# GAT phase: the edge-metadata load is split into a source-index load and a later target-index load

A Trainium2 kernel in raw Bass, reviewed for correctness before it was run.

## The reference

~~~python
import numpy as np
import jax
import jax.numpy as jnp
def _softmax(x, axis=-1):
    return jax.nn.softmax(x, axis=axis)
def _gelu(x):
    return jax.nn.gelu(x, approximate=True)
def _silu(x):
    return jax.nn.silu(x)
def _sigmoid(x):
    return jax.nn.sigmoid(x)
def _layernorm(x, axis=-1, eps=1e-05):
    m = jnp.mean(x, axis=axis, keepdims=True)
    v = jnp.var(x, axis=axis, keepdims=True)
    return (x - m) / jnp.sqrt(v + eps)
def _scatter_add(tgt, idx, src, axis=0):
    return tgt.at[idx].add(src)
def _segment_sum(src, seg, n):
    return jax.ops.segment_sum(src, seg, n)
kernel_name = 'mk_gnn_resnorm_d2_gnn_r8_48f0ff'
def setup_inputs(seed: int=0):
    np.random.seed(seed)
    _w = jnp.asarray
    def _rec_inputs():
        import jax
        import jax.numpy as jnp
        _gk = jax.random.key(seed)
        x = -0.000202 + 1 * jax.random.normal(jax.random.fold_in(_gk, 1), (6250, 128), jnp.float32)
        _s = jax.random.randint(jax.random.fold_in(_gk, 2), (100000,), 0, 6250, jnp.int32)
        _d = jax.random.randint(jax.random.fold_in(_gk, 3), (100000,), 0, 6250, jnp.int32)
        _loop = jnp.arange(6250, dtype=jnp.int32)
        src = jnp.concatenate([_s, _d, _loop])
        dst = jnp.concatenate([_d, _s, _loop])
        _o = jnp.argsort(dst, stable=True)
        src = src[_o]
        dst = dst[_o]
        edge_attr_64 = -7.08334e-05 + 0.999895 * jax.random.normal(jax.random.fold_in(_gk, 12), (206250, 64), jnp.float32)
        return (x, src, dst, edge_attr_64)
    x, src, dst, edge_attr_64 = _rec_inputs()
    def _L0_gnn_setup():
        import jax, jax.numpy as jnp
        import numpy as np
        N_NODES = 6250
        N_EDGES = 75000
        IN_DIM = 128
        EDGE_DIM = 64
        OUT_DIM = 128
        AVG_D_LOG = 2.5
        EPS = 1e-05
        POST_IN = (4 * 3 + 1) * IN_DIM
        key = jax.random.key(seed)
        ks = jax.random.split(key, 10)
        node_feat = jax.random.normal(ks[0], (N_NODES, IN_DIM), dtype=jnp.float32)
        edge_feat = jax.random.normal(ks[1], (N_EDGES, EDGE_DIM), dtype=jnp.float32)
        src = jax.random.randint(ks[2], (N_EDGES,), 0, N_NODES, dtype=jnp.int32)
        dst = jax.random.randint(ks[3], (N_EDGES,), 0, N_NODES, dtype=jnp.int32)
        pre_in = 2 * IN_DIM + EDGE_DIM
        W_pre = jax.random.normal(ks[4], (pre_in, IN_DIM), dtype=jnp.float32) / np.sqrt(pre_in)
        b_pre = jnp.zeros((IN_DIM,), dtype=jnp.float32)
        W_post1 = jax.random.normal(ks[5], (POST_IN, OUT_DIM), dtype=jnp.float32) / np.sqrt(POST_IN)
        b_post1 = jnp.zeros((OUT_DIM,), dtype=jnp.float32)
        W_post2 = jax.random.normal(ks[6], (OUT_DIM, OUT_DIM), dtype=jnp.float32) / np.sqrt(OUT_DIM)
        b_post2 = jnp.zeros((OUT_DIM,), dtype=jnp.float32)
        return {'node_feat': node_feat, 'edge_feat': edge_feat, 'src': src, 'dst': dst, 'W_pre': W_pre, 'b_pre': b_pre, 'W_post1': W_post1, 'b_post1': b_post1, 'W_post2': W_post2, 'b_post2': b_post2}
    _L0_gnn_all = _L0_gnn_setup()
    _L0_gnn_in = {k: v for k, v in _L0_gnn_all.items() if k in ('W_pre', 'b_pre', 'W_post1', 'b_post1', 'W_post2', 'b_post2')}
    del _L0_gnn_all
    def _L1_gnn_setup():
        import jax, jax.numpy as jnp
        import numpy as np
        N = 6250
        IN_DIM = 128
        OUT_DIM = 128
        HEADS = 2
        EPS = 1e-05
        NEG_SLOPE = 0.2
        def _add_self_loops(edge_index, num_nodes):
            loop = jnp.arange(num_nodes, dtype=edge_index.dtype)
            src = jnp.concatenate([edge_index[0], loop])
            dst = jnp.concatenate([edge_index[1], loop])
            return (src, dst)
        def _layernorm(h, gamma, beta):
            mu = jnp.mean(h, axis=-1, keepdims=True)
            var = jnp.mean(jnp.square(h - mu), axis=-1, keepdims=True)
            return (h - mu) * jax.lax.rsqrt(var + EPS) * gamma + beta
        def _silu(h):
            return h * jax.nn.sigmoid(h)
        def _gcn_conv(x, src, dst, W, b, num_nodes):
            h = x @ W
            deg = jnp.zeros((num_nodes,), h.dtype).at[dst].add(1.0)
            dinv = jnp.where(deg > 0, jax.lax.rsqrt(jnp.maximum(deg, 1.0)), 0.0)
            norm = dinv[src] * dinv[dst]
            msg = h[src] * norm[:, None]
            out = jnp.zeros((num_nodes, h.shape[1]), h.dtype).at[dst].add(msg)
            return out + b
        def _gat_conv(x, src, dst, W, att_src, att_dst, b, num_nodes, heads):
            C = W.shape[1] // heads
            h = (x @ W).reshape(num_nodes, heads, C)
            a_src = jnp.sum(h * att_src, axis=-1)
            a_dst = jnp.sum(h * att_dst, axis=-1)
            e = a_src[src] + a_dst[dst]
            e = jnp.where(e > 0, e, NEG_SLOPE * e)
            m = jax.ops.segment_max(e, dst, num_segments=num_nodes)
            ex = jnp.exp(e - m[dst])
            den = jax.ops.segment_sum(ex, dst, num_segments=num_nodes)
            alpha = ex / den[dst]
            msg = h[src] * alpha[:, :, None]
            out = jnp.zeros((num_nodes, heads, C), h.dtype).at[dst].add(msg)
            return jnp.mean(out, axis=1) + b
        key = jax.random.key(seed)
        ks = jax.random.split(key, 9)
        x = jax.random.normal(ks[0], (N, IN_DIM), dtype=jnp.float32)
        edge_index = jax.random.randint(ks[1], (2, 100000), 0, N, dtype=jnp.int64)
        s = 1.0 / np.sqrt(IN_DIM)
        gcn_w = jax.random.uniform(ks[2], (IN_DIM, OUT_DIM), jnp.float32, -s, s)
        gcn_b = jnp.zeros((OUT_DIM,), jnp.float32)
        so = 1.0 / np.sqrt(OUT_DIM)
        gat_w = jax.random.uniform(ks[3], (OUT_DIM, HEADS * OUT_DIM), jnp.float32, -so, so)
        att_src = jax.random.uniform(ks[4], (HEADS, OUT_DIM), jnp.float32, -so, so)
        att_dst = jax.random.uniform(ks[5], (HEADS, OUT_DIM), jnp.float32, -so, so)
        gat_b = jnp.zeros((OUT_DIM,), jnp.float32)
        ln_gamma = jnp.ones((OUT_DIM,), jnp.float32)
        ln_beta = jnp.zeros((OUT_DIM,), jnp.float32)
        return dict(x=x, edge_index=edge_index, gcn_w=gcn_w, gcn_b=gcn_b, gat_w=gat_w, att_src=att_src, att_dst=att_dst, gat_b=gat_b, ln_gamma=ln_gamma, ln_beta=ln_beta)
    _L1_gnn_all = _L1_gnn_setup()
    _L1_gnn_in = {k: v for k, v in _L1_gnn_all.items() if k in ('gcn_w', 'gcn_b', 'gat_w', 'att_src', 'att_dst', 'gat_b', 'ln_gamma', 'ln_beta')}
    del _L1_gnn_all
    return {'x': x, 'src': src, 'dst': dst, 'edge_attr_64': edge_attr_64, 'L0_gnn_W_pre': _L0_gnn_in['W_pre'], 'L0_gnn_b_pre': _L0_gnn_in['b_pre'], 'L0_gnn_W_post1': _L0_gnn_in['W_post1'], 'L0_gnn_b_post1': _L0_gnn_in['b_post1'], 'L0_gnn_W_post2': _L0_gnn_in['W_post2'], 'L0_gnn_b_post2': _L0_gnn_in['b_post2'], 'L1_gnn_gcn_w': _L1_gnn_in['gcn_w'], 'L1_gnn_gcn_b': _L1_gnn_in['gcn_b'], 'L1_gnn_gat_w': _L1_gnn_in['gat_w'], 'L1_gnn_att_src': _L1_gnn_in['att_src'], 'L1_gnn_att_dst': _L1_gnn_in['att_dst'], 'L1_gnn_gat_b': _L1_gnn_in['gat_b'], 'L1_gnn_ln_gamma': _L1_gnn_in['ln_gamma'], 'L1_gnn_ln_beta': _L1_gnn_in['ln_beta']}
def reference(x, src, dst, edge_attr_64, L0_gnn_W_pre, L0_gnn_b_pre, L0_gnn_W_post1, L0_gnn_b_post1, L0_gnn_W_post2, L0_gnn_b_post2, L1_gnn_gcn_w, L1_gnn_gcn_b, L1_gnn_gat_w, L1_gnn_att_src, L1_gnn_att_dst, L1_gnn_gat_b, L1_gnn_ln_gamma, L1_gnn_ln_beta):
    import jax
    import jax.numpy as jnp
    def _L0_gnn_ref(node_feat, edge_feat, src, dst, W_pre, b_pre, W_post1, b_post1, W_post2, b_post2):
        import jax, jax.numpy as jnp
        import numpy as np
        N_NODES = 6250
        N_EDGES = 75000
        IN_DIM = 128
        EDGE_DIM = 64
        OUT_DIM = 128
        AVG_D_LOG = 2.5
        EPS = 1e-05
        POST_IN = (4 * 3 + 1) * IN_DIM
        N = node_feat.shape[0]
        z2 = jnp.concatenate([node_feat[src], node_feat[dst], edge_feat], axis=-1)
        e = jax.nn.relu(z2 @ W_pre + b_pre)
        deg = jax.ops.segment_sum(jnp.ones((e.shape[0],), e.dtype), dst, num_segments=N)
        safe_deg = jnp.maximum(deg, 1.0)[:, None]
        s = jax.ops.segment_sum(e, dst, num_segments=N)
        mean = s / safe_deg
        mean_sq = jax.ops.segment_sum(e * e, dst, num_segments=N) / safe_deg
        var = jax.nn.relu(mean_sq - mean * mean)
        std = jnp.sqrt(var + EPS)
        mx = jax.ops.segment_max(e, dst, num_segments=N)
        mn = jax.ops.segment_min(e, dst, num_segments=N)
        has_edges = (deg > 0)[:, None]
        mean = jnp.where(has_edges, mean, 0.0)
        mx = jnp.where(has_edges, mx, 0.0)
        mn = jnp.where(has_edges, mn, 0.0)
        std = jnp.where(has_edges, std, 0.0)
        agg = jnp.concatenate([mean, mx, mn, std], axis=-1)
        logd = jnp.log(deg + 1.0)[:, None]
        amp = agg * (logd / AVG_D_LOG)
        att = agg * jnp.where(deg[:, None] > 0, AVG_D_LOG / jnp.maximum(logd, EPS), 0.0)
        h_agg = jnp.concatenate([agg, amp, att], axis=-1)
        h = jnp.concatenate([node_feat, h_agg], axis=-1)
        h = jax.nn.relu(h @ W_post1 + b_post1)
        h = h @ W_post2 + b_post2
        return h + node_feat
    def _L1_gnn_ref(x, edge_index, gcn_w, gcn_b, gat_w, att_src, att_dst, gat_b, ln_gamma, ln_beta):
        import jax, jax.numpy as jnp
        import numpy as np
        N = 6250
        IN_DIM = 128
        OUT_DIM = 128
        HEADS = 2
        EPS = 1e-05
        NEG_SLOPE = 0.2
        def _add_self_loops(edge_index, num_nodes):
            loop = jnp.arange(num_nodes, dtype=edge_index.dtype)
            src = jnp.concatenate([edge_index[0], loop])
            dst = jnp.concatenate([edge_index[1], loop])
            return (src, dst)
        def _layernorm(h, gamma, beta):
            mu = jnp.mean(h, axis=-1, keepdims=True)
            var = jnp.mean(jnp.square(h - mu), axis=-1, keepdims=True)
            return (h - mu) * jax.lax.rsqrt(var + EPS) * gamma + beta
        def _silu(h):
            return h * jax.nn.sigmoid(h)
        def _gcn_conv(x, src, dst, W, b, num_nodes):
            h = x @ W
            deg = jnp.zeros((num_nodes,), h.dtype).at[dst].add(1.0)
            dinv = jnp.where(deg > 0, jax.lax.rsqrt(jnp.maximum(deg, 1.0)), 0.0)
            norm = dinv[src] * dinv[dst]
            msg = h[src] * norm[:, None]
            out = jnp.zeros((num_nodes, h.shape[1]), h.dtype).at[dst].add(msg)
            return out + b
        def _gat_conv(x, src, dst, W, att_src, att_dst, b, num_nodes, heads):
            C = W.shape[1] // heads
            h = (x @ W).reshape(num_nodes, heads, C)
            a_src = jnp.sum(h * att_src, axis=-1)
            a_dst = jnp.sum(h * att_dst, axis=-1)
            e = a_src[src] + a_dst[dst]
            e = jnp.where(e > 0, e, NEG_SLOPE * e)
            m = jax.ops.segment_max(e, dst, num_segments=num_nodes)
            ex = jnp.exp(e - m[dst])
            den = jax.ops.segment_sum(ex, dst, num_segments=num_nodes)
            alpha = ex / den[dst]
            msg = h[src] * alpha[:, :, None]
            out = jnp.zeros((num_nodes, heads, C), h.dtype).at[dst].add(msg)
            return jnp.mean(out, axis=1) + b
        num_nodes = x.shape[0]
        src, dst = _add_self_loops(edge_index, num_nodes)
        h = _gcn_conv(x, src, dst, gcn_w, gcn_b, num_nodes)
        h = _silu(_layernorm(h, ln_gamma, ln_beta))
        h = _gat_conv(h, src, dst, gat_w, att_src, att_dst, gat_b, num_nodes, HEADS)
        h = _silu(_layernorm(h, ln_gamma, ln_beta))
        return h
    edge_index = jnp.stack([src, dst])
    x = _layernorm(x + _L0_gnn_ref(x, edge_attr_64, src, dst, L0_gnn_W_pre, L0_gnn_b_pre, L0_gnn_W_post1, L0_gnn_b_post1, L0_gnn_W_post2, L0_gnn_b_post2), axis=-1)
    x = _layernorm(x + _L1_gnn_ref(x, edge_index, L1_gnn_gcn_w, L1_gnn_gcn_b, L1_gnn_gat_w, L1_gnn_att_src, L1_gnn_att_dst, L1_gnn_gat_b, L1_gnn_ln_gamma, L1_gnn_ln_beta), axis=-1)
    return x
_drawn_inputs = setup_inputs
def setup_inputs(seed=0):
    import zlib
    import numpy as np
    out = dict(_drawn_inputs(seed))
    spreads = {'L0_gnn_b_pre': (0.0, 0.1),
     'L0_gnn_b_post1': (0.0, 0.1),
     'L0_gnn_b_post2': (0.0, 0.1),
     'L1_gnn_gcn_b': (0.0, 0.1),
     'L1_gnn_gat_b': (0.0, 0.1),
     'L1_gnn_ln_gamma': (1.0, 0.2),
     'L1_gnn_ln_beta': (0.0, 0.1)}
    factors = {'L1_gnn_att_src': 8.0, 'L1_gnn_att_dst': 8.0}
    for name, (base, spread) in spreads.items():
        noise = np.random.default_rng([zlib.crc32(name.encode()), seed]).standard_normal(out[name].shape)
        drawn = base * np.exp(spread * noise) if base else spread * noise
        out[name] = jnp.asarray(drawn.astype(out[name].dtype))
    for name, factor in factors.items():
        out[name] = (out[name] * factor).astype(out[name].dtype)
    return out
~~~

## The kernel before

This version passed the check below.

Parts that the change does not touch are left out, as marked.

~~~python
from contextlib import ExitStack
import concourse.bass as bass
from concourse import mybir
F32 = mybir.dt.float32
BF16 = mybir.dt.bfloat16
F16 = mybir.dt.float16
I32 = mybir.dt.int32
ALU = mybir.AluOpType
ACT = mybir.ActivationFunctionType
ds = bass.ds
N = 6250
E = 206250
NP = 6400
NB = NP // 128
CH = 512
NPR = (E + 2 * CH - 1) // (2 * CH)
NCH = 2 * NPR
EP = NCH * CH
COLS = EP // 128
W = 32
WB0 = 64
TMAX = 816
TJ = (TMAX + 127) // 128
TP = TJ * 128
TK = 2 * TMAX + 24
TLESS = 64
BIG = 1.0e30
EPS = 1e-5
WD = 6
DW = 30
DB = WD * DW
ND = 23
NW = ND * DW
JB = 6
JF = 4
JN = JF + (ND - 1) * JB
RUN = 256
NR = (NW + 127) // 128
FAR = 2.0 ** 22
KW = 64 + W
GROUPS = [(g * 512, min(512, NP - g * 512)) for g in range((NP + 511) // 512)]
class Entry:
# ... lines 43 to 46 left out
    def slot(self, m):
        return self.o % m
    def uses(self, m, n=0):
        return (self.i + (self.o + m * (1 + n))) // m
    def first(self, m):
        return isinstance(self.i, int) and self.i + self.o < m
def pipeline(eng, T, U, D, stages):
    for i in range(D):
        for lag, f in stages:
# ... lines 56 to 76 left out
def build(nc, d, out, upto=99):
    with ExitStack() as top:
        def sem(name):
            return top.enter_context(nc.semaphore(name))
        def sbt(stack, name, shape, dt=F32):
            return stack.enter_context(nc.sbuf_tensor(name, shape, dt))
        def pst(stack, name, shape, dt=F32):
            return stack.enter_context(nc.psum_tensor(name, shape, dt))
        def dram(name, shape, dt=F32):
            return nc.dram_tensor(name, shape, dt).ap()
        Atab = dram("Atab", [NP, 128])
        Btab = dram("Btab", [NP, 128])
        MM = dram("MM", [2, EP], BF16)
        MD = dram("MD", [NCH, 128, 12], I32)
        DF = dram("DF", [EP])
        TBI = dram("TBI", [2 * TP], I32)
        TBF = dram("TBF", [TP], F32)
        X1D = dram("X1D", [NP, 128])
        XS = dram("XS", [NP, 128])
        RPD = dram("RPD", [NP])
        VL = dram("VL", [EP + 384, 2])
        WTD = dram("WTD", [2, NR * 128])
        TAB = dram("TAB", [NP, 130])
        ADT = dram("ADT", [NP, 2])
        DQ = dram("DQ", [3, NP])
        DEG = dram("DEG", [NP])
# ... lines 103 to 115 left out
        with ExitStack() as ph:
# ... lines 117 to 230 left out
            def _(e):
# ... lines 232 to 235 left out
                def chunks(g):
                    n = min(128, NCH - g * 128)
                    e.dma_start(mc[0:n, g % 3, :, :], d["meta"][g * 128:g * 128 + n, :, :]).then_inc(p_mc[g], 16)
                chunks(0)
                e.dma_start(dn[:, :], d["lin"][1:1 + EP].rearrange("(p t) -> p t", p=128)).then_inc(p_idx, 16)
# ... lines 241 to 244 left out
                for k in range(8):
                    e.mul(acc[:, 3 + k // 4, k % 4 * 1600:(k % 4 + 1) * 1600], ones[:, 0:1].to_broadcast([128, 1600]), 0.0).then_inc(p_z, 1)
                for b in range(NB):
                    g = b // 5
# ... lines 249 to 267 left out
            def _(e):
                ch = Chain(e, p_d)
                R = lambda k: rows[0:1, k, 0:NCH]
# ... lines 271 to 279 left out
                Q = lambda k: rows[0:1, k, 0:NPR]
# ... lines 281 to 393 left out
def wait(e, s, v):
    if not isinstance(v, int) or v > 0:
        e.wait_ge(s, v)
def keep(e, regs, j, b):
    e.reg_mov(regs[j.slot(len(regs))], b)
    return b
def kept(e, regs, j):
    return e.snap(regs[j.slot(len(regs))], min_val=0, max_val=N)
def wait_sync(e, s, v, pad):
# ... lines 403 to 410 left out
def wait_pair(e, s, j, n):
    if j.o % 2 == 0:
        e.wait_ge(s[j.slot(4) // 2], n * j.uses(4))
def base_of(e, tb, j):
    return e.value_load(tb[0:1, ds(j.at() + TMAX, 1)], min_val=0, max_val=N)
def phase_l0(nc, d, v):
    sbt, pst = v["sbt"], v["pst"]
    used = []
    def sem(name):
        used.append(nc.alloc_semaphore(name=name))
# ... lines 421 to 424 left out
    with ExitStack() as ph:
        ms = sbt(ph, "ms", [128, 4, 4], I32)
        md = sbt(ph, "md", [128, 4, 8], I32)
        ZR = sbt(ph, "ZR", [128, 4, CH])
        WB = sbt(ph, "WB", [128, 4, 128])
        dstb = tb[:, :].bitcast(F32).rearrange("p (a n) -> p a n", a=4)
        mm2 = sbt(ph, "mm2", [128, 2, 2, 2 * CH], BF16)
        G = sbt(ph, "G", [128, 4, 4, 128])
        EE = sbt(ph, "EE", [128, 4, 2, CH])
        oh = sbt(ph, "oh", [128, 4, 8, W])
        ohb = sbt(ph, "ohb", [128, 4, 4, W], BF16)
        ST = sbt(ph, "ST", [128, 2, 2, CH])
        BS = sbt(ph, "BS", [128, 2, 2, CH])
        SN = sbt(ph, "SN", [128, 2, 2, 128])
        I2 = sbt(ph, "I2", [128, 2, W])
        Z = pst(ph, "Z", [128, CH])
        ET = [pst(ph, f"ET{k}", [128, CH]) for k in range(2)]
        SS = pst(ph, "SS", [128, 512])
        SX = pst(ph, "SX", [128, 512])
        BK = [pst(ph, f"BK{k}", [128, CH]) for k in range(2)]
        TT = pst(ph, "TT", [128, 512])
# ... lines 446 to 477 left out
        U, D = 4, 8
        @blk.sync
        def _(e):
            for k in range(4):
                e.dma_start(WB[0:64, k, :], d["wpre"][256:320, :]).then_inc(l_we, 16)
            T = load_T(e, tb, 0)
            regs = [e.alloc_register(f"l_chunk{k}") for k in range(4)]
            def loads(j):
                if j.o % 2:
                    return
                o = Entry(j.i, j.o + 1)
                c = keep(e, regs, j, pair_of(e, tb, j))
                bases = base_of(e, tb, j), base_of(e, tb, o)
                k, e0, done = j.slot(4), c * CH, j.at(-2)
                r = k // 2
                two = slice(k, k + 2)
                if not j.first(4):
                    wait_sync(e, l_g[k], 64 * j.uses(4, -1), s_sync)
                    wait_sync(e, l_g[k + 1], 64 * j.uses(4, -1), s_sync)
                e.dma_start(ms[:, two, :], d["meta"][ds(c, 2), :, 0:4].rearrange("a p s -> p a s")).then_inc(l_ms[r], 16)
                if not j.first(4):
                    wait_sync(e, s_p1, done, s_sync)
                e.dma_start(ZR[0:64, two, :].rearrange("p a n -> p (a n)"), d["eft"][:, ds(e0, 2 * CH)]).then_inc(l_in[r], 16)
                for h in range(2):
                    e.dma_start(WB[64:KW, k + h, :], Btab[ds(bases[h], W), :]).then_inc(l_in[r], 16)
                if not j.first(4):
                    wait_sync(e, s_zr, done, s_sync)
                e.dma_start(dstb[64:KW, two, :].rearrange("p a n -> p (a n)"),
                            DF[ds(e0, 2 * CH)].partition_broadcast(W)).then_inc(l_db[r], 16)
            def load_dst(j):
                if j.o % 2:
                    return
                k = j.slot(4)
                c = e.snap(regs[k], min_val=0, max_val=NCH - 2)
                if not j.first(4):
                    wait_sync(e, s_oh, j.at(-2), s_sync)
                e.dma_start(md[:, k:k + 2, :], MD[ds(c, 2), :, 4:12].rearrange("a p s -> p a s")).then_inc(l_md[k // 2], 16)
            pipeline(e, T, U, D, [(0, loads), (2, load_dst)])
        @blk.gpsimd
        def _(e):
            T = load_T(e, tb, 0)
            def gather(j):
                k = j.slot(4)
                wait_pair(e, l_ms, j, 16)
                if not j.first(4):
                    wait(e, s_d2, j.at(-3))
                e.sem_inc(s_pool, 1)
                for s in range(4):
                    e.indirect_dma_start(G[:, k, s, :], None, Atab,
                                         bass.IndirectOffsetOnAxis(ap=ms[:, k, s:s + 1], axis=0)).then_inc(l_g[k], 16)
            pipeline(e, T, U, D, [(0, gather)])
        @blk.vector
        def _(e):
# ... lines 531 to 535 left out
            T = load_T(e, tb, 0)
# ... lines 537 to 541 left out
            def d2(j):
                wait(e, s_p1, j.at(1))
                wait(e, l_g[j.slot(4)], 64 * j.uses(4))
                e.tensor_tensor(EE[:, j.slot(4), 1, :], Z[:, :],
                                G[:, j.slot(4), :, :].rearrange("p s f -> p (s f)"), ALU.add).then_inc(s_d2, 1)
            def hot(j):
                k = j.slot(4)
                wait_pair(e, l_md, j, 16)
                if not j.first(4):
                    wait(e, s_p4, j.at(-3))
                e.scalar_tensor_tensor(oh[:, k, :, :], iotaW[:, 0:W].unsqueeze(1).to_broadcast([128, 8, W]),
                                       baseF[:, ds(j.at(), 1)],
                                       md[:, k, :].unsqueeze(2).to_broadcast([128, 8, W]),
                                       ALU.add, ALU.is_equal).then_inc(s_oh, 1)
            def d3(j):
                k, q = j.slot(4), j.slot(2)
                wait(e, s_p2t, j.at(1))
                wait_pair(e, l_m, j, 16)
                if not j.first(1):
                    wait(e, s_d3, j.at())
                e.tensor_tensor_scan(ST[:, q, 0, :], mm2[:, k // 2, 0, ds(k % 2 * CH, CH)], ET[q][:, :], ST[:, 1 - q, 0, CH - 1:CH],
                                     ALU.mult, ALU.max)
                e.tensor_tensor_scan(ST[:, q, 1, :], mm2[:, k // 2, 1, ds(k % 2 * CH, CH)], ET[q][:, :], ST[:, 1 - q, 1, CH - 1:CH],
                                     ALU.max, ALU.min).then_inc(s_d3, 1)
            regs = [e.alloc_register(f"l_base{k}") for k in range(4)]
            def base(j):
                keep(e, regs, j, base_of(e, tb, j))
            def d4(j, S, n, lo, turn, s_out):
                b = kept(e, regs, j)
                wait(e, s_t1, turn)
                if not j.first(1):
                    wait(e, s_out, j.at())
                a = acc[:, lo:lo + n, ds(b, W)]
# ... lines 575 to 577 left out
            def d4b(j):
                d4(j, S2v[j.slot(2)], 2, 3, j.at(3), s_d4b)
            pipeline(e, T, U, D, [(6, d4a), (8, d4b), (4, base), (2, d2), (0, d1), (3, hot), (4, d3)])
        @blk.scalar
        def _(e):
            T = load_T(e, tb, 0)
# ... lines 584 to 593 left out
            def masks(j):
# ... lines 595 to 597 left out
                r = j.slot(4) // 2
                if not j.first(4):
                    wait(e, s_d3, j.at(-2))
                    e.sem_inc(s_pad, 1)
# ... lines 602 to 610 left out
            def e1(j):
                wait(e, s_p2, j.at(1))
                if j.first(1):
                    e.wait_ge(s_i, 3)
                if not j.first(2):
                    wait(e, s_t1, j.at(-1))
                q = j.slot(2)
                p = slice(2 * q * W, (2 * q + 2) * W)
                e.copy(SN[p, q, :, :], SS[p, 0:256].rearrange("p (a n) -> p a n", a=2)).then_inc(s_e1, 1)
            def e2(j):
# ... lines 621 to 624 left out
                e.copy(SN[p, q, :, :], SX[p, 0:256].rearrange("p (a n) -> p a n", a=2)).then_inc(s_e2, 1)
            pipeline(e, T, U, D, [(5, e1), (2, a1), (2, masks), (3, half), (5, a2a), (5, a2b), (6, e2)])
        @blk.tensor
        def _(e):
            e.wait_ge(l_we, 64)
            e.wait_ge(s_i, 3)
            T = load_T(e, tb, 0)
            def p1(j):
                q, k = j.slot(2), j.slot(4)
                wait(e, s_zr, j.at(1))
                wait_pair(e, l_in, j, 48)
                if not j.first(1):
                    wait(e, s_d2, j.at())
                for s in range(4):
# ... lines 639 to 658 left out
            def turn(j):
                wait(e, s_e1, j.at(1))
                wait(e, s_e2, j.at(-1))
                if not j.first(1):
                    wait(e, s_d4a, j.at())
                wait(e, s_d4b, j.at(-2))
# ... lines 665 to 688 left out
            def p4(j):
# ... lines 690 to 695 left out
                mm.then_inc(s_p4, 1)
            pipeline(e, T, U, D, [(6, p4), (5, p3a), (5, p3b), (1, p1), (5, t1), (7, t2), (3, p2)])
    recycle(nc, used)
def steps(n, stages, before=None):
    for i in range(n + max(lag for lag, _ in stages)):
        if before is not None and i < n:
            before(i)
        for lag, f in stages:
            if 0 <= i - lag < n:
                f(i - lag)
def recycle(nc, used):
# ... lines 707 to 711 left out
    for s in used:
        nc.release_semaphore(s)
def phase_n1(nc, d, v):
    sbt, pst = v["sbt"], v["pst"]
    used = []
    def sem(name):
        used.append(nc.alloc_semaphore(name=name))
# ... lines 719 to 722 left out
    NG = len(GROUPS)
    with ExitStack() as ph:
# ... lines 725 to 746 left out
        PP = [pst(ph, f"PP{k}", [128, 512]) for k in range(3)]
        PY = pst(ph, "PY", [128, 512])
        TR = [pst(ph, f"TR{k}", [128, 512]) for k in range(2)]
        XT = pst(ph, "XT", [128, 512])
        DG = pst(ph, "DG", [128, 512])
# ... lines 752 to 787 left out
        def _(e):
# ... lines 789 to 794 left out
            e.dma_start(b2[:, :], d["b2"]).then_inc(n_w, 16)
            def load(g):
                c, n, _ = cols(g)
                if g >= 3:
# ... lines 799 to 807 left out
            def store(g):
# ... lines 809 to 813 left out
                for t, a in ((X1D, x1[:, g % 2, 0:nb, :]), (XS, acc[:, 0, c].rearrange("p (b f) -> p b f", f=128))):
                    e.dma_start(t[c, :].rearrange("(b p) f -> p b f", p=128), a).then_inc(n_o[g % 2], 16)
            steps(NG, [(0, load), (5, store)])
            e.wait_ge(n_rp, 16)
            for k in range(2):
# ... lines 819 to 1008 left out
def phase_sum(nc, d, v):
    sbt, pst = v["sbt"], v["pst"]
    used = []
    def sem(name):
        used.append(nc.alloc_semaphore(name=name))
        return used[-1]
    acc, ident, iotaW = v["acc"], v["ident"], v["iotaW"]
    XS, RPD, VL, WTD, tb, baseF = v["XS"], v["RPD"], v["VL"], v["WTD"], v["tb"], v["baseF"]
    s_sync, s_pool = v["s_sync"], v["s_pool"]
    with ExitStack() as ph:
        iotaD = sbt(ph, "iotaD", [128, WD * NB], F16)
        iotaR = sbt(ph, "iotaR", [128, RUN])
        wb = sbt(ph, "wbs", [128, NR])
        VA = sbt(ph, "VA", [128, 2, 2, NR * 128])
# ... lines 1023 to 1028 left out
        wc = sbt(ph, "wc", [128, 2, NR])
        wi = sbt(ph, "wi", [128, NR], I32)
        jt = sbt(ph, "jt", [1, 4], I32)
        jf = sbt(ph, "jf", [1, 3])
        cf = sbt(ph, "cf", [1, TMAX])
        meta = sbt(ph, "metac", [128, 4, 12], I32)
        G = sbt(ph, "Gc", [128, 4, 4, 128])
        oh = sbt(ph, "ohc", [128, 4, 4, W])
        CP = [pst(ph, f"CP{k}", [128, 512]) for k in range(2)]
        OT = [pst(ph, f"OT{k}", [128, 512]) for k in range(2)]
        S = [pst(ph, f"Sc{k}", [128, 512]) for k in range(2)]
        TV = [pst(ph, f"TV{k}", [128, 512]) for k in range(2)]
        rest = acc[:, 2:5, :].rearrange("p a n -> p (a n)")
        C = [rest[:, k * NB * DB:(k + 1) * NB * DB].rearrange("p (h n) -> p h n", h=NB) for k in range(2)]
        before = rest[:, NB * DB:NB * DB + 4 * NR * RUN]
        R = before[:, 0:2 * NR * RUN].rearrange("p (g n) -> p g n", g=NR)
        mr = before[:, 2 * NR * RUN:3 * NR * RUN].rearrange("p (g n) -> p g n", g=NR)
        vm = before[:, 3 * NR * RUN:4 * NR * RUN].rearrange("p (g n) -> p g n", g=NR)
        l_mt = [sem(f"c_mt{k}") for k in range(4)]
        l_g = [v["sem"](f"c_g{k}") for k in range(4)]
        l_r = v["sem"]("c_r")
        l_rr = sem("c_rr")
# ... lines 1051 to 1071 left out
        def entry0(e):
            return e.value_load(jt[0:1, 0:1], min_val=0, max_val=TMAX - JN - 8)
        def entries(e):
            return e.value_load(jt[0:1, 1:2], min_val=4, max_val=TMAX - JN) + JN
        def nth(e, j0, x):
            return e.bass.s_assert_within(j0 + x.at(), 0, TMAX - 1, skip_runtime_bounds_check_because="the gathered entries end by TMAX")
        def blocks(e, f):
            f(0, 0, 0, [Entry(0, o) for o in range(4, JF)])
            with e.bass.Fori(0, (ND - 1) // 2, 1, engines=bass.OrderedEngineSet([e.engine])) as i:
                for u in range(2):
                    f(i * (2 * DW) + (1 + u) * DW, (DW + u * DW) % 4, 1 + u,
                      [Entry(i * (2 * JB) + JF, u * JB + o) for o in range(JB)])
        def last_entries(e, X, f):
            with e.bass.Fori(JN, X, 4, engines=bass.OrderedEngineSet([e.engine])) as i:
                for o in range(4):
                    f(Entry(i, o))
# ... lines 1088 to 1090 left out
        def _(e):
# ... lines 1092 to 1100 left out
            j0 = entry0(e)
            def load(x):
                k = x.slot(4)
                c = e.value_load(tb[0:1, ds(nth(e, j0, x), 1)], min_val=0, max_val=NCH - 1)
                if not x.first(4):
                    wait_sync(e, l_g[k], 64 * x.uses(4, -1), s_sync)
                    wait_sync(e, s_oh, x.at(-3), s_sync)
                e.dma_start(meta[:, k, :], d["meta"][ds(c, 1), :, :].rearrange("a p s -> (a p) s")).then_inc(l_mt[k], 16)
            for o in range(4):
                load(Entry(0, o))
            e.wait_ge(s_lim, 1)
            e.dma_start(WTD.rearrange("(a k) n -> a k n", a=1), wt[:, :, :]).then_inc(l_wt, 16)
            e.wait_ge(l_wt, 16)
            e.dma_start(wc[:, :, :], WTD.rearrange("k (g p) -> p k g", p=128), allow_slow_non_contiguous=True).then_inc(l_wt, 16)
            with e.bass.Fori(4, entries(e), 4, engines=bass.OrderedEngineSet([e.engine])) as i:
                for o in range(4):
                    load(Entry(i, o))
        @blk.gpsimd
        def _(e):
# ... lines 1120 to 1125 left out
            def gather(x):
                k = x.slot(4)
                wait(e, l_mt[k], 16 * x.uses(4))
                if not x.first(4):
                    wait(e, s_mm, x.at(-3))
                e.sem_inc(s_pool, 1)
                for s in range(4):
                    e.indirect_dma_start(G[:, k, s, :], None, XS,
                                         bass.IndirectOffsetOnAxis(ap=meta[:, k, s:s + 1], axis=0)).then_inc(l_g[k], 16)
            e.wait_ge(s_jt, 1)
            X = entries(e)
# ... lines 1137 to 1139 left out
            for g in range(NR):
                e.indirect_dma_start(R[:, g, :], None, VL,
                                     bass.IndirectOffsetOnAxis(ap=wi[:, g:g + 1], axis=0)).then_inc(l_r, 16)
            gather(Entry(0, 2))
            gather(Entry(0, 3))
            with e.bass.Fori(4, X, 4, engines=bass.OrderedEngineSet([e.engine])) as i:
                for o in range(4):
                    gather(Entry(i, o))
        @blk.vector
        def _(e):
# ... lines 1150 to 1207 left out
            def onehot(x):
                k = x.slot(4)
                wait(e, l_mt[k], 16 * x.uses(4))
                if not x.first(4):
                    wait(e, s_mm, x.at(-3))
                e.scalar_tensor_tensor(oh[:, k, :, :], iotaW[:, 0:W].unsqueeze(1).to_broadcast([128, 4, W]),
                                       baseF[:, ds(nth(e, j0, x), 1)],
                                       meta[:, k, 4:8].unsqueeze(2).to_broadcast([128, 4, W]),
                                       ALU.add, ALU.is_equal).then_inc(s_oh, 1)
            def add(x):
                b = e.value_load(tb[0:1, ds(nth(e, j0, x) + TMAX, 1)], min_val=0, max_val=N)
                wait(e, s_mm, x.at(1))
                if not x.first(1):
                    wait(e, s_ad, x.at())
                a = acc[:, 1, ds(b, W)]
                e.tensor_tensor(a, a, S[x.slot(2)][:, 0:W], ALU.add).then_inc(s_ad, 1)
            def entry(x):
                onehot(x)
                if not x.first(3):
                    add(Entry(x.i, x.o - 3))
            def block(w0, k0, b, es):
# ... lines 1229 to 1288 left out
        def _(e):
            e.sem_inc(s_ap, 2)
            e.wait_ge(s_jt, 1)
            X = entries(e)
# ... lines 1293 to 1298 left out
            def gathered(x):
                k, q = x.slot(4), x.slot(2)
                wait(e, s_oh, x.at(1))
                wait(e, l_g[k], 64 * x.uses(4))
                if not x.first(2):
                    wait(e, s_ad, x.at(-1))
                for s in range(4):
                    m = e.matmul(S[q][:, 0:W], G[:, k, s, :], oh[:, k, s, :], start=(s == 0), stop=(s == 3))
                m.then_inc(s_mm, 1)
            def entry(x):
                if not x.first(2):
                    gathered(Entry(x.i, x.o - 2))
            def block(w0, k0, b, es):
# ... lines 1312 to 1346 left out
def phase_gcn(nc, d, v):
    sem, sbt, pst = v["sem"], v["sbt"], v["pst"]
    acc, ident, ones, dinv = v["acc"], v["ident"], v["ones"], v["dinv"]
    TAB, ADT = v["TAB"], v["ADT"]
    NG = len(GROUPS)
    with ExitStack() as ph:
# ... lines 1353 to 1362 left out
        Q = [pst(ph, f"Q{k}", [128, 512]) for k in range(2)]
        HT = pst(ph, "HT", [128, 512])
        AB = pst(ph, "AB", [128, 512])
        LR = [pst(ph, f"LR{k}", [128, 512]) for k in range(2)]
        PV = AB[:, 500:504]
# ... lines 1368 to 1432 left out
        def _(e):
# ... lines 1434 to 1468 left out
            def gg(g):
# ... lines 1470 to 1472 left out
                AV = AB[:, 0:4 * nb].rearrange("p (b k) -> p b k", k=4)
# ... lines 1474 to 1481 left out
                ch.raises(s_g)
            def first(g):
                f1(g)
                if g == 0:
# ... lines 1486 to 1489 left out
                    ch.raises(s_vv)
            steps(NG, [(1, f2), (0, first), (3, gg)])
        @blk.scalar
        def _(e):
            def r(g):
                nb = cols(g)[2]
                e.wait_ge(s_f1, g + 1)
                e.activation(rs[:, g % 2, 0:nb], rs[:, g % 2, 0:nb], ACT.Sqrt).then_inc(s_rs, 1)
            def h(g):
                nb, q = cols(g)[2], g % 2
                e.wait_ge(s_f2, g + 1)
                if g >= 4:
                    e.wait_ge(s_o[g % 4], 32 * (g // 4))
                    e.wait_ge(s_t, g - 3)
                e.activation(ts[:, g % 4, 0:nb, 0:128], zz[:, q, 0:nb, :], ACT.Silu).then_inc(s_h, 1)
            def c1(g):
                c, n, nb = cols(g)
                e.wait_ge(s_t, g + 1)
                for h in range(2):
                    i = e.copy(acc[:, 1 + h, c], HT[:, 0:n])
                i.then_inc(s_c1, 1)
            def scaled(g):
                _, n, _ = cols(g)
                e.wait_ge(s_ab, g + 1)
                if g >= 1:
                    e.wait_ge(s_g, g)
                for h in range(2):
                    i = e.mul(lr[0:1, h, 0:n], LR[h][0:1, 0:n], 0.2)
                i.then_inc(s_lr, 1)
            def store(g):
                c, n, nb = cols(g)
                q = g % 4
                e.wait_ge(s_g, g + 1)
                e.dma_start(TAB[c, :].rearrange("(b p) f -> p b f", p=128), ts[:, q, 0:nb, :]).then_inc(s_o[q], 16)
                e.dma_start(ADT[c, :].rearrange("(b p) f -> p b f", p=128), adt[:, q, 0:nb, :]).then_inc(s_o[q], 16)
            steps(NG, [(4, store), (2, c1), (1, h), (0, r), (3, scaled)])
            for k in range(4):
                e.wait_ge(s_o[k], 32 * len(range(k, NG, 4)))
def load_pairs(e, tb):
    return e.value_load(tb[0:1, TK + 2:TK + 3], min_val=(NCH - TLESS) // 2, max_val=(TMAX - TLESS) // 2) + TLESS // 2
def phase_gat(nc, d, v):
    sem, sbt, pst = v["sem"], v["sbt"], v["pst"]
    acc, baseF, tb, iotaW = v["acc"], v["baseF"], v["tb"], v["iotaW"]
    ident, ones, TAB, ADT = v["ident"], v["ones"], v["TAB"], v["ADT"]
    with ExitStack() as ph:
        meta = sbt(ph, "metat", [128, 4, 2, 12], I32)
        G = sbt(ph, "Gt", [128, 4, 4, 2, 130])
        ad = sbt(ph, "ad", [128, 4, 1])
        iob = sbt(ph, "iobt", [128, 2, 2, W])
        neq = sbt(ph, "neqt", [128, 2, 4, 2, W])
        M = sbt(ph, "M", [128, 2, 4, 2, W, 2])
        TE = sbt(ph, "TE", [128, 2, CH])
        EX = sbt(ph, "EX", [128, 2, CH])
        P = sbt(ph, "P", [128, 2, CH])
        US = sbt(ph, "US", [128, 2, 128])
        lt = sbt(ph, "lt", [128, 2, 3])
        ln = sbt(ph, "ln", [1, 2, 4 * W])
        df = sbt(ph, "df", [1, 2, 4 * W])
        sc = sbt(ph, "sc", [1, 4, 4 * W])
        nl = sbt(ph, "nl", [128, 2, 1])
        dsum = sbt(ph, "dsum", [128, 4, 1])
        neg = sbt(ph, "neg", [1, 1])
        MT = [pst(ph, f"MT{k}", [128, CH]) for k in range(2)]
        PT = [pst(ph, f"PT{k}", [128, CH]) for k in range(2)]
        UU = pst(ph, "UU", [128, 512])
        RW = pst(ph, "RW", [128, 512])
        FR = [pst(ph, f"FR{k}", [128, 512]) for k in range(2)]
        l_mt = [sem(f"g_mt{k}") for k in range(4)]
        l_g = [sem(f"g_g{k}") for k in range(4)]
        s_iob = sem("g_iob")
        s_nq = sem("g_nq")
        s_m = sem("g_m")
        s_t1 = sem("g_t1")
        s_mx = sem("g_mx")
        s_lt0 = sem("g_lt0")
        s_lt = sem("g_lt")
        s_a1 = sem("g_a1")
        s_t2 = sem("g_t2")
        s_l1 = sem("g_l1")
        s_df = sem("g_df")
        s_st = sem("g_st")
        s_lk = sem("g_lk")
        s_sc = sem("g_sc")
        s_t3 = sem("g_t3")
        s_nl = sem("g_nl")
        s_ex = sem("g_ex")
        s_t4 = sem("g_t4")
        s_p = sem("g_p")
        s_t5 = sem("g_t5")
        s_us = sem("g_us")
        s_t6 = sem("g_t6")
        s_u1 = sem("g_u1")
        s_u = sem("g_u")
        s_i = sem("g_i")
        s_pool = v["s_pool"]
        s_sync = v["s_sync"]
        blk = ph.enter_context(nc.Block())
        U, D = 4, 8
        def base(e, j, h):
            return e.value_load(tb[0:1, ds(j.at() * 2 + (TMAX + h), 1)], min_val=0, max_val=N)
        @blk.sync
        def _(e):
            T = load_pairs(e, tb)
            def load(j):
                k = j.slot(4)
                c = e.value_load(tb[0:1, ds(j.at() * 2, 1)], min_val=0, max_val=NCH - 2)
                bases = base(e, j, 0), base(e, j, 1)
                if not j.first(4):
                    wait_sync(e, s_a1, j.at(-3), s_sync)
                    wait_sync(e, s_lt0, j.at(-3), s_sync)
                e.dma_start(meta[:, k, :, :], d["meta"][ds(c, 2), :, :].rearrange("a p s -> p a s")).then_inc(l_mt[k], 16)
                for h in range(2):
                    e.dma_start(ad[64 * h:64 * h + 64, k, :], ADT[ds(bases[h], W), :].rearrange("n (h a) -> (n h) a", a=1)).then_inc(l_mt[k], 16)
            pipeline(e, T, U, D, [(0, load)])
        @blk.gpsimd
        def _(e):
            T = load_pairs(e, tb)
            def gather(j):
                k = j.slot(4)
                wait(e, l_mt[k], 48 * j.uses(4))
                if not j.first(4):
                    wait(e, s_t5, j.at(-3))
                e.sem_inc(s_pool, 1)
                for h in range(2):
                    for s in range(4):
                        e.indirect_dma_start(G[:, k, s, h, :], None, TAB,
                                             bass.IndirectOffsetOnAxis(ap=meta[:, k, h, s:s + 1], axis=0)).then_inc(l_g[k], 16)
            pipeline(e, T, U, D, [(0, gather)])
        @blk.vector
        def _(e):
            e.memset(neg[:, :], -1.0).then_inc(s_i, 1)
            T = load_pairs(e, tb)
            regs = [[e.alloc_register(f"g_base{k}{h}") for k in range(4)] for h in range(2)]
            L = lambda b: acc[0:1, 3:5, ds(b, W)]
            row = lambda t, q, h: t[:, q, 64 * h:64 * h + 64].rearrange("p (n h) -> p h n", h=2)
            def window(j):
                e.tensor_tensor(iob[:, j.slot(2), :, :], iotaW[:, 0:W].unsqueeze(1).to_broadcast([128, 2, W]),
                                baseF[:, ds(j.at() * 2, 2)].unsqueeze(2).to_broadcast([128, 2, W]), ALU.add).then_inc(s_iob, 1)
            def outside(j):
                k, q = j.slot(4), j.slot(2)
                wait(e, l_mt[k], 48 * j.uses(4))
                wait(e, s_iob, j.at(1))
                e.tensor_tensor(neq[:, q, :, :, :], iob[:, q:q + 1, :, :].to_broadcast([128, 4, 2, W]),
                                meta[:, k, :, 4:8].rearrange("p a s -> p s a").unsqueeze(3).to_broadcast([128, 4, 2, W]),
                                ALU.not_equal).then_inc(s_nq, 1)
            def masked(j):
                k, q = j.slot(4), j.slot(2)
                wait(e, l_g[k], 128 * j.uses(4))
                wait(e, s_nq, j.at(1))
                for h in range(2):
                    i = e.scalar_tensor_tensor(M[:, q, :, :, :, h].rearrange("p s a n -> p (s a) n"),
                                               neq[:, q, :, :, :].rearrange("p s a n -> p (s a) n"), -BIG,
                                               G[:, k, :, :, 128 + h:129 + h].rearrange("p s a c -> p (s a) c").to_broadcast([128, 8, W]),
                                               ALU.mult, ALU.add)
                i.then_inc(s_m, 1)
            def highest(j):
                k, q = j.slot(4), j.slot(2)
                wait(e, s_t1, j.at(1))
                e.tensor_reduce(lt[:, q, 0:1], MT[q][:, :], mybir.AxisListType.X, ALU.max).then_inc(s_mx, 1)
                wait(e, s_mx, j.at(1))
                e.tensor_tensor(lt[:, q, 1:2], lt[:, q, 0:1], ad[:, k, :], ALU.add).then_inc(s_lt0, 1)
                wait(e, s_lt0, j.at(1))
                e.scalar_tensor_tensor(lt[:, q, 2:3], lt[:, q, 1:2], 0.2, lt[:, q, 1:2], ALU.mult, ALU.max).then_inc(s_lt, 1)
            def maxima(j):
                q = j.slot(2)
                bases = [keep(e, regs[h], j, base(e, j, h)) for h in range(2)]
                wait(e, s_t2, j.at(1))
                wait(e, s_st, j.at() * 2)
                for h in range(2):
                    new = RW[0:1, 64 * h:64 * h + 64].rearrange("p (n h) -> p h n", h=2)
                    if h:
                        wait(e, s_st, j.at() * 2 + 1)
                    e.tensor_tensor(row(ln, q, h), L(bases[h]), new, ALU.max).then_inc(s_l1, 1)
                    wait(e, s_l1, j.at() * 2 + (h + 1))
                    e.tensor_tensor(row(df, q, h), L(bases[h]), row(ln, q, h), ALU.subtract).then_inc(s_df, 1)
                    wait(e, s_df, j.at() * 2 + (h + 1))
                    e.tensor_tensor(L(bases[h]), L(bases[h]), new, ALU.max).then_inc(s_st, 1)
            def leak(j):
                q = j.slot(2)
                wait(e, s_a1, j.at(1))
                e.scalar_tensor_tensor(TE[:, q, :], TE[:, q, :], 0.2, TE[:, q, :], ALU.mult, ALU.max).then_inc(s_lk, 1)
            def update(j):
                q = j.slot(2)
                bases = [kept(e, regs[h], j) for h in range(2)]
                wait(e, s_t6, j.at(1))
                for h in range(2):
                    b = bases[h]
                    part = lambda p, o: FR[q][p, o + 64 * h:o + 64 * h + 64].rearrange("p (n h) -> p h n", h=2)
                    wait(e, s_u, j.at() * 2 + h)
# ... lines 1679 to 1686 left out
                    i.then_inc(s_u, 1)
            pipeline(e, T, U, D, [(2, maxima), (1, window), (1, outside), (2, leak), (1, masked), (4, update), (1, highest)])
        @blk.scalar
        def _(e):
            T = load_pairs(e, tb)
            def scores(j):
                k, q = j.slot(4), j.slot(2)
                wait(e, s_mx, j.at(1))
                wait(e, l_mt[k], 48 * j.uses(4))
                if not j.first(2):
                    wait(e, s_ex, j.at(-1))
                e.activation(TE[:, q, :], MT[q][:, :], ACT.Identity, bias=ad[:, k, 0:1]).then_inc(s_a1, 1)
# ... lines 1699 to 1713 left out
            def sums(j):
                wait(e, s_t5, j.at(1))
                e.copy(US[:, j.slot(2), :], UU[:, 0:128]).then_inc(s_us, 1)
            pipeline(e, T, U, D, [(3, turned), (2, factors), (2, weights), (3, sums), (1, scores)])
        @blk.tensor
        def _(e):
            e.wait_ge(s_i, 1)
            T = load_pairs(e, tb)
            def t1(j):
                q = j.slot(2)
                wait(e, s_m, j.at(1))
                if not j.first(2):
                    wait(e, s_a1, j.at(-1))
                for s in range(4):
# ... lines 1728 to 1752 left out
            def t6(j):
                k, q = j.slot(4), j.slot(2)
                wait(e, s_us, j.at(1))
                if not j.first(2):
                    wait(e, s_u, j.at(-1) * 2)
                e.transpose(FR[q][:, 0:128], US[:, q, :], ident[:, :])
                e.matmul(FR[q][:, 128:256], ones[0:1, :], sc[:, k, :], start=True, stop=True)
                e.matmul(FR[q][0:64, 256:384], dsum[:, k, :].to_broadcast([128, 64]), ident[:, :],
                         start=True, stop=True).then_inc(s_t6, 1)
            pipeline(e, T, U, D, [(2, t2), (3, t5), (2, t3), (1, t1), (2, t4), (3, t6)])
def phase_n3(nc, d, v, out):
    sem, sbt, pst = v["sem"], v["sbt"], v["pst"]
    acc, ident, X1D = v["acc"], v["ident"], v["X1D"]
    NG, NB, R = len(GROUPS), NP // 128, 3
    with ExitStack() as ph:
# ... lines 1768 to 1781 left out
        H = [[pst(ph, f"H{h}{k}", [128, 512]) for k in range(2)] for h in range(2)]
        DN = pst(ph, "DN", [128, 512])
# ... lines 1784 to 1809 left out
        def _(e):
# ... lines 1811 to 1813 left out
            for k, t in enumerate(("gatb", "gamma", "beta")):
                e.dma_start(gb[:, k, :], d[t].partition_broadcast(128)).then_inc(w, 16)
            def load(g):
                c, n, nb = cols(g)
                if g >= R:
                    e.wait_ge(s_y, g - R + 1)
                e.dma_start(x1[:, g % R, 0:nb, :], X1D[c, :].rearrange("(b p) f -> p b f", p=128)).then_inc(s_x[g % R], 16)
            def store(g):
# ... lines 1822 to 1828 left out
                else:
                    e.dma_start(out[c.start:N, :], oo[0:N - c.start, q, 0, :]).then_inc(s_o[q], 16)
            steps(NG, [(0, load), (4, store)])
            for k in range(R):
                e.wait_ge(s_o[k], 16 * len(range(k, NG, R)))
# ... lines 1834 to 1953 left out
def lay_out(x, src, dst, edge_attr_64, np):
# ... lines 1955 to 1958 left out
    lin = np.concatenate([minus, dst, minus])
    chunks = lambda a: a.reshape(NCH, 4, 128)
    a = {
        "xT": np.concatenate([np.asarray(x).T, np.zeros((128, NP - N), np.float32)], axis=1),
        "lin": lin,
        "meta": np.concatenate([chunks(x).transpose(0, 2, 1) for x in (src, dst, lin[2:])], axis=2),
        "eft": np.concatenate([np.asarray(edge_attr_64).T, np.zeros((64, pad), np.float32)], axis=1),
    }
    return a
# ... lines 1968 to 1986 left out
def make(nc, arrays, upto=99):
    d = {k: nc.dram_tensor("in_" + k, x.shape, mybir.dt.from_np(x.dtype), kind="ExternalInput").ap()
         for k, x in arrays.items()}
    out = nc.dram_tensor("out_0_dram", (N, 128), F32, kind="ExternalOutput").ap()
# ... lines 1991 to 2001 left out
~~~

## The change

The GAT phase used to fetch all twelve metadata columns of a chunk pair in one DMA, and the gathers waited for that DMA together with the two attention-term loads. The new version fetches the four source columns into a separate ring `mg` with its own semaphores `l_mg`, so gathers start as soon as their indices arrive. The four target columns and the `ad` rows follow two steps later on the same queue, with the chunk number kept in a ring of four registers. The unused last four columns are no longer loaded.

~~~diff
--- before.py
+++ after.py
@@ -1531,9 +1531,10 @@
     sem, sbt, pst = v["sem"], v["sbt"], v["pst"]
     acc, baseF, tb, iotaW = v["acc"], v["baseF"], v["tb"], v["iotaW"]
     ident, ones, TAB, ADT = v["ident"], v["ones"], v["TAB"], v["ADT"]
     with ExitStack() as ph:
-        meta = sbt(ph, "metat", [128, 4, 2, 12], I32)
+        mg = sbt(ph, "mgt", [128, 4, 2, 4], I32)
+        meta = sbt(ph, "metat", [128, 4, 2, 4], I32)
         G = sbt(ph, "Gt", [128, 4, 4, 2, 130])
         ad = sbt(ph, "ad", [128, 4, 1])
         iob = sbt(ph, "iobt", [128, 2, 2, W])
         neq = sbt(ph, "neqt", [128, 2, 4, 2, W])
@@ -1553,8 +1554,9 @@
         PT = [pst(ph, f"PT{k}", [128, CH]) for k in range(2)]
         UU = pst(ph, "UU", [128, 512])
         RW = pst(ph, "RW", [128, 512])
         FR = [pst(ph, f"FR{k}", [128, 512]) for k in range(2)]
+        l_mg = [sem(f"g_mg{k}") for k in range(4)]
         l_mt = [sem(f"g_mt{k}") for k in range(4)]
         l_g = [sem(f"g_g{k}") for k in range(4)]
         s_iob = sem("g_iob")
         s_nq = sem("g_nq")
@@ -1589,32 +1591,39 @@
             return e.value_load(tb[0:1, ds(j.at() * 2 + (TMAX + h), 1)], min_val=0, max_val=N)
         @blk.sync
         def _(e):
             T = load_pairs(e, tb)
+            regs = [e.alloc_register(f"g_chunk{k}") for k in range(4)]
+            def load_src(j):
+                k = j.slot(4)
+                c = keep(e, regs, j, e.value_load(tb[0:1, ds(j.at() * 2, 1)], min_val=0, max_val=NCH - 2))
+                if not j.first(4):
+                    wait_sync(e, l_g[k], 128 * j.uses(4, -1), s_sync)
+                e.dma_start(mg[:, k, :, :], d["meta"][ds(c, 2), :, 0:4].rearrange("a p s -> p a s")).then_inc(l_mg[k], 16)
             def load(j):
                 k = j.slot(4)
-                c = e.value_load(tb[0:1, ds(j.at() * 2, 1)], min_val=0, max_val=NCH - 2)
+                c = e.snap(regs[k], min_val=0, max_val=NCH - 2)
                 bases = base(e, j, 0), base(e, j, 1)
                 if not j.first(4):
                     wait_sync(e, s_a1, j.at(-3), s_sync)
                     wait_sync(e, s_lt0, j.at(-3), s_sync)
-                e.dma_start(meta[:, k, :, :], d["meta"][ds(c, 2), :, :].rearrange("a p s -> p a s")).then_inc(l_mt[k], 16)
+                e.dma_start(meta[:, k, :, :], d["meta"][ds(c, 2), :, 4:8].rearrange("a p s -> p a s")).then_inc(l_mt[k], 16)
                 for h in range(2):
                     e.dma_start(ad[64 * h:64 * h + 64, k, :], ADT[ds(bases[h], W), :].rearrange("n (h a) -> (n h) a", a=1)).then_inc(l_mt[k], 16)
-            pipeline(e, T, U, D, [(0, load)])
+            pipeline(e, T, U, D, [(0, load_src), (2, load)])
         @blk.gpsimd
         def _(e):
             T = load_pairs(e, tb)
             def gather(j):
                 k = j.slot(4)
-                wait(e, l_mt[k], 48 * j.uses(4))
+                wait(e, l_mg[k], 16 * j.uses(4))
                 if not j.first(4):
                     wait(e, s_t5, j.at(-3))
                 e.sem_inc(s_pool, 1)
                 for h in range(2):
                     for s in range(4):
                         e.indirect_dma_start(G[:, k, s, h, :], None, TAB,
-                                             bass.IndirectOffsetOnAxis(ap=meta[:, k, h, s:s + 1], axis=0)).then_inc(l_g[k], 16)
+                                             bass.IndirectOffsetOnAxis(ap=mg[:, k, h, s:s + 1], axis=0)).then_inc(l_g[k], 16)
             pipeline(e, T, U, D, [(0, gather)])
         @blk.vector
         def _(e):
             e.memset(neg[:, :], -1.0).then_inc(s_i, 1)
@@ -1629,9 +1638,9 @@
                 k, q = j.slot(4), j.slot(2)
                 wait(e, l_mt[k], 48 * j.uses(4))
                 wait(e, s_iob, j.at(1))
                 e.tensor_tensor(neq[:, q, :, :, :], iob[:, q:q + 1, :, :].to_broadcast([128, 4, 2, W]),
-                                meta[:, k, :, 4:8].rearrange("p a s -> p s a").unsqueeze(3).to_broadcast([128, 4, 2, W]),
+                                meta[:, k, :, :].rearrange("p a s -> p s a").unsqueeze(3).to_broadcast([128, 4, 2, W]),
                                 ALU.not_equal).then_inc(s_nq, 1)
             def masked(j):
                 k, q = j.slot(4), j.slot(2)
                 wait(e, l_g[k], 128 * j.uses(4))
~~~

## The check

The check is the build for the chip, then a run in the instruction-level simulator with its race detector on. The run must end, and the outputs must be finite and agree with the reference within bounds. The ways it can end:

A. it passes
B. a data race: two accesses to the same memory (SBUF, PSUM or DRAM) that nothing orders, a PSUM bank conflict among them
C. a semaphore race: a wait that different increments can meet, or an increment or clear that is not ordered with a wait and can change what the wait sees
D. deadlock or hang: instructions wait on each other for ever, whether the build finds the cycle, the simulator stops, or the run times out
E. NaN or inf turns up in an output or on the way
F. wrong values: finite, but they differ from the reference by more than the check allows
G. a read of memory that was never written or still holds another tile's data, or an access out of bounds
H. the build refuses the kernel: no space, an operand or instruction that the hardware rules do not allow, or a check of the builder such as low-precision accumulation
I. the chip stops the program with an error

## The review, before the run

**`mg` ring (new, four slots).** The writer is `load_src` on sync and the only visible reader is the indirect DMA in `gather`.
- Read after write: `wait(e, l_mg[k], 16 * j.uses(4))`. One DMA of 16 per use, and `uses(4)` is j//4+1, so the counts match.
- Reuse: `wait_sync(e, l_g[k], 128 * j.uses(4, -1), s_sync)`. A gather issues 2·4 DMAs of 16, which is 128. For j=4 the wait is 128, so gather(0) has fully landed and its indices have been read.
- The load fills all 128×2×4 elements of a slot, so nothing unwritten is read.

**Semaphore races.**
- `l_mg[k]`: load_src(j+4) issues only after gather(j) has landed, hence after gather(j) passed its wait.
- `l_g[k]`: gather(j+4) needs `l_mg` from load_src(j+4), which follows sync's wait. It also needs `s_t5` at j+1, which follows masked(j)'s wait. No later increment can meet an earlier wait. The Trainium skill's DMA page warns about DMAs sharing a semaphore while in flight; here every wait asks for the full sum of all issued uses.
- `l_mt[k]`: still 48 per use. Its visible waiters, `outside` and `scores`, precede `s_lt0` and `s_a1`, which load(j+4) awaits.

**`meta` and `ad` reuse.** load(j) waits for `s_a1` and `s_lt0` at j-3, so entry j-4 is done. `s_lt0`(j-4) follows `s_t1`, `s_m` and `s_nq`, so `outside` has read `meta`. The reads of `ad` by `highest` and `scores` are covered by those same two waits.

**`G` reuse.** `gather` no longer waits on `l_mt`, which used to imply a1(j-4). It still waits for `s_t5` of j-4, which comes later in that entry's chain than masked and a1. No ordering is lost.

**Deadlock.** At sync step i, load_src(i) precedes load(i-2).
- load_src(i) needs gather(i-4), which needs t5(i-8). Reaching t5(i-8) in program order on vector, scalar and tensor needs loads up to about i-7, issued at sync step i-5.
- load(i-2) needs a1(i-6) and lt0(i-6), which need load(i-6), issued at step i-4.
- outside(j) needs load(j), which sits behind load_src(j+2), hence gather(j-2) and t5(j-6). Vector has already run update(j-4) by then, so t5(j-4) is finished.
- No cycle, and several steps of slack.

**Registers.** load_src(i) writes slot i%4 and load(i-2) reads slot (i-2)%4, which is rewritten only at i+2. The loop step is four, so slots stay fixed across trips and in the drain. Phase L0's `load_dst` uses the same keep and snap pattern at lag 2.

**Layout.** Columns are src 0:4, dst 4:8 and next-dst 8:12, as `lay_out` concatenates them. `mg` takes 0:4 and `meta` takes 4:8. `outside` now reads `meta[:, k, :, :]` rearranged to p s a, the same values as before. The indices `mg[:, k, h, s:s + 1]` match the order `p a s`. The DMA form with four columns and two chunks already exists in L0 (`ms`).

**Resources.** SBUF falls from 384 to 256 bytes per partition for these tiles. Four semaphores are added, taking GAT from 33 to 37. They come from the unrecycled pool, but three large phases release theirs, and the overview page of the Trainium skill gives 256. Sync gains four registers, giving eight kept ones visible against twelve visible on vector.

**Numerics.** Arithmetic is unchanged.

**Least trust.** The left-out stages (`turned`, `factors`, `weights`, t2 to t5) could in principle index the old twelve-column `meta`. Nothing visible in GAT uses columns 8:12, and those stages work on scores and PSUM results. The total semaphore count is the other thing not fully visible.

Chances: A 92%, B 2%, C 1%, D 1%, E 0.5%, F 1%, G 0.5%, H 1.5%, I 0.5%.

Forecast: A.

## The result

The version passed the check. It also gave the right result on a Trainium2 chip.

## Which parts matter

Each of these was run through the same check:

- the change without its part at lines 1600 to 1603 (from `e.dma_start(meta[:, k, :, :], d["meta"][ds(c, 2), :, :].rearrange("a p`) of the kernel before: was refused by the build ("AssertionError: in_.size() = 3072, out.size() = 1024 in_.shape = (128, 2, 12), out.shape = (128, 2, 4) /   line 1592, in phase_gat: @blk.sync /   line 1612, in _: pipeline(e, T, U, D, [(0, load)])")
- the change without its part at lines 1609 to 1609 (from `wait(e, l_mt[k], 48 * j.uses(4))`) of the kernel before: passed the check

## Why

**What decides.** The full change passed the check and gave the right result on a Trainium2 chip. The order of accesses below is read from the code.

**`mg`, write before read.** `load_src` writes slot k and adds 16 to `l_mg[k]`. `gather` waits with `wait(e, l_mg[k], 16 * j.uses(4))`, one DMA per use, so entry 0 waits for 16 and entry 4 for 32 on slot 0.

The run with the old wait `wait(e, l_mt[k], 48 * j.uses(4))` put back also passed. Sync issues `load_src(j)` two steps before `load(j)`, so in that variant the indices were requested earlier than the data awaited. It shows that this check does not depend on the new wait.

It does not show that the order is safe without it. `l_mt[k]` counts other DMAs, and the Trainium skill's page "DMA: Bandwidth & Descriptors" tells the author to wait on the first DMA's own semaphore. Why the race detector accepted the variant is not shown.

**`mg`, read before reuse.** Each gather issues 2·4 indirect DMAs of 16, which makes 128 on `l_g[k]`. `wait_sync(e, l_g[k], 128 * j.uses(4, -1), s_sync)` asks for 128 at entry 4 and 256 at entry 8. So every gather that reads the slot's indices has landed before the slot is rewritten. A wait for 64 at entry 4 could pass while some of them are still outstanding (not run).

**`meta` and `ad`.** `load(j)` waits for `s_a1` and `s_lt0` at `j.at(-3)`, so entry j-4 has passed both. `masked` waits for `s_nq` from `outside`, t1 waits for `s_m` and `highest` waits for `s_t1`, so `s_lt0` also covers the read of `meta`. `gather` no longer reads `meta`, so these waits need not cover it.

**`G`.** `wait(e, s_t5, j.at(-3))` is unchanged. The bodies of `t5` and the other left-out stages cannot be read above.

**Shapes and columns.** The source is sliced to 0:4 for `mg` and 4:8 for `meta`; `lay_out` concatenates src, dst and `lin[2:]` in that order. With lines 1600 to 1603 left unchanged, the build refused: `in_.shape = (128, 2, 12), out.shape = (128, 2, 4)`. The slice must therefore change together with the tile.

That part also holds the `pipeline` call. The refusal came first, so what a missing `load_src` stage would do is not shown.

**Chunk register.** `keep` writes register i%4 at sync step i, and `load(i-2)` reads register (i-2)%4, which is rewritten at step i+2. A lag of four would read the new chunk number instead, because `load_src` stands first in the list (not run).

**Progress.** In sync's order `load_src(i)` stands before `load(i-2)`. `load_src(i)` waits for `gather(i-4)`, which waits for t5 of i-8. On the visible order, that entry needs loads up to about i-7, issued at sync step i-5. `load(i-2)` waits for entry i-6, loaded at step i-4. Both lie earlier in sync's order, so no cycle appears.

**Not settled.** No run that got past the build removed the `l_g` reuse wait, altered the register ring or changed the lag. No timing is shown, so whether the earlier gathers save time is open.

## On a chip

The full version gave the right result on a Trainium2 chip, so for the printed version little is left open beyond timing and rarer interleavings. The variant that waits on `l_mt` was shown passing only the check.

## The review in hindsight

The review was right. The deciding step was to treat `mg` as a ring of its own and count both sides: "One DMA of 16 per use" against `l_mg`, and "A gather issues 2·4 DMAs of 16, which is 128" against the reuse wait. It then asked what the removed `l_mt` wait in `gather` used to imply, and closed that with `s_t5`.

Its shape check, "`mg` takes 0:4 and `meta` takes 4:8", covers the place where the first part-run was refused. The register ring was checked against the lag of two and the loop step of four. The worry about left-out stages still indexing twelve columns did not come true.

One thing it left unsaid: it did not ask whether the check would notice if `gather` waited on the wrong semaphore. The part-run shows that, for `l_mt`, it did not. The forecast does not depend on this.

## What to carry to other kernels

When one DMA is split into two with separate semaphores, give each tile its own count: increments per use against the wait before the read, and the consumer's completions against the wait before reuse. Change the source slice together with the tile's shape; the build refused a twelve-column source for a four-column tile. Do not take a passing check as proof that a consumer waits on the right DMA: here a wait on a later DMA's semaphore passed as well, although the DMA page tells the author to wait on the first DMA's own semaphore.
